# Mamba-style layer with gathered embeddings, selective scan and routed low-rank projection

A Trainium2 kernel in raw Bass, and a series of changes to it. Each change is traced through the code, then its result is given.

Every engine queue runs the same pass loop from b = -1 to nb, 64 steps per pass and 34 in the last, and one pass overlaps three batches: the tail of batch b - 1, the scan of batch b, and the embedding and input projection of batch b + 1. In each scan step GpSimd forms `dBx`, VectorE scans it into `h_sb`, TensorE transposes the states into `hT_ps`, and VectorE accumulates them into `y_acc`. Every sixteen steps `y_back` transposes `y_acc` into `m_ps`, and `gate` reads it into `xcg`. The PSUM buffers `m_ps`, `x_ps` and `fill_ps`, and SBUF buffers such as `h_row` and `hnT`, are shared by several phases, while `xm` and `xmT` are rewritten for every batch. Only counted semaphores order the queues against each other, with wait values computed from the pass and the step.

## The inputs

The reference program's inputs, by name, type and shape:

~~~text
x: int32 [8, 512]
L0_tok_probs: float32 [8]
L0_tok_E_in: float32 [8, 50257, 32]
L0_tok_W_out: float32 [8, 1024, 32]
L0_attn_in_proj_w: float32 [1024, 4096]
L0_attn_conv_w: float32 [2048, 4]
L0_attn_conv_b: float32 [2048]
L0_attn_x_proj_w: float32 [96, 2048]
L0_attn_dt_proj_w: float32 [2048, 64]
L0_attn_dt_bias: float32 [2048]
L0_attn_A_log: float32 [2048, 16]
L0_attn_D_param: float32 [2048]
L0_attn_out_proj_w: float32 [1024, 2048]
L0_attn_dt_ln_w: float32 [64]
L0_attn_B_ln_w: float32 [16]
L0_attn_C_ln_w: float32 [16]
L0_ffn_W: float32 [1024, 1024]
L0_ffn_b: float32 [1024]
L0_ffn_A: float32 [64, 1024]
L0_ffn_B: float32 [1024, 64]
L0_ffn_gate_w: float32 [4, 1024]
L0_ffn_gate_b: float32 [4]
~~~

## The kernel

This version passes the check below. Parts that the changes do not touch are left out, as marked.

~~~python
from contextlib import ExitStack
import concourse.bass as bass
from concourse import mybir
ALU = mybir.AluOpType
ACT = mybir.ActivationFunctionType
AX = mybir.AxisListType
F32 = mybir.dt.float32
I32 = mybir.dt.int32
P = 128
TB = 4
GT = 4
EPS_LN = 1e-5
EPS_RMS = 1e-6
NEWTON = 3
ROOT_OPS = 2 + 4 * NEWTON
NORM_OPS = 4 + ROOT_OPS + 1
STEPS = 64
O_AT = 0
L3_AT = 17
FL_AT = 21
F_AT = 21
ROUTE_T_AT = 24
E0_AT = 12
E1_AT = 20
E2_AT = 29
E3_AT = 31
X_AT = 36
XP_LAG = 5
BC_AT = 57
BCT_AT = 58
DT_AT = 8
DT_AT3 = 60
W_O, W_F, W_I = 0, 16, 24
def z_tiles(s):
    if 52 <= s < 56:
        return [s - 52]
    if 56 <= s < 60:
        return [4 + 2 * (s - 56), 5 + 2 * (s - 56)]
    if 60 <= s < 64:
        return [12 + s - 60]
    return []
def dt_tiles(s):
    g, n = s // 16, s % 16
    if g < 3:
        return [n - DT_AT] if DT_AT <= n < DT_AT + GT else []
    return [2 * (s - DT_AT3), 2 * (s - DT_AT3) + 1] if DT_AT3 <= s < DT_AT3 + 2 else []
def ge(eng, sem, value):
    if isinstance(value, int) and value <= 0:
        return
    eng.wait_ge(sem, value)
class It:
    def __init__(self, b, nb):
# ... lines 53 to 64 left out
    def w_count(self, pos):
        return self.w_base + (pos - self.w_first) // 4
def build(nc, ids, ein, wout, probs_col, w_in, conv_w, conv_b, wx, dtw, dt_bias, a_log, d_par, ln_w,
          w_o, w_f, ag, bt, gate_b, out):
    NB, L, H = out.shape
    DT = conv_w.shape[1]
    KH = H // P
    R = dtw.shape[0]
    N = a_log.shape[2]
    E = wx.shape[2]
    LR = bt.shape[0] - 1
    NR = ag.shape[2] - LR
    GROUPS = DT // GT
    assert GROUPS * N == STEPS and L == TB * P
    h_dram = nc.dram_tensor("h_spill", (NB, L, H), F32, kind="Internal").ap()
    xc_dram = nc.dram_tensor("xc_spill", (NB, DT, P, L), F32, kind="Internal").ap()
    sz_dram = nc.dram_tensor("silu_z_spill", (NB, DT, P, L), F32, kind="Internal").ap()
    y_dram = nc.dram_tensor("y_spill", (NB, DT, P, L), F32, kind="Internal").ap()
    b_dram = nc.dram_tensor("b_rows", (NB, 1, N * L), F32, kind="Internal").ap()
    with ExitStack() as ctx:
        def sb(name, shape, dt=F32):
            return ctx.enter_context(nc.sbuf_tensor(name, shape, dt))
        def psum(name, shape):
            return ctx.enter_context(nc.psum_tensor(name, shape, F32))
        def sem(name):
            return ctx.enter_context(nc.semaphore(name))
        w_ring = sb("w_ring", [P, 4, 1024])
        hnT = sb("hnT", [P, KH, L])
        res = sb("res", [P, TB, H])
        res_flat = res[:, :, :].rearrange("p a b -> p (a b)")
        cz = res_flat[:, 0:2048].rearrange("p (s t) -> p s t", s=4)
        xin = res_flat[:, 2048:2048 + 2 * 516].rearrange("p (s t) -> p s t", s=2)
        q_reg = sb("q_reg", [P, 2048])
        y_in = q_reg[:, :].rearrange("p (s i t) -> p s i t", s=2, i=2)
        lowT = q_reg[:, 0:1024].rearrange("p (b k t) -> p b k t", b=4, k=2)
        hn = q_reg[:, 1024:2048]
        h_row = sb("h_row", [P, H])
        low = sb("low", [P, TB, 256])
        idx = sb("idx", [P, TB], I32)
        wout_sb = sb("wout_sb", [P, 2, H])
        wx_sb = sb("wx_sb", [P, DT, E])
        dtw_sb = sb("dtw_sb", [R, L])
        ag_sb = sb("ag_sb", [P, KH, LR + NR])
        bt_sb = sb("bt_sb", [LR + 1, H])
        dt_sb = sb("dt_sb", [P, 2, GT, L])
        u_sb = sb("u_sb", [P, 2, GT, L])
        sp_tmp = sb("sp_tmp", [P, 2, L])
# ... lines 112 to 142 left out
        m_ps = psum("m_ps", [P, L])
        hT_ps = psum("hT_ps", [P, 2, L])
        w_loaded = [sem(f"w_loaded{j}") for j in range(4)]
        w_used = [sem(f"w_used{j}") for j in range(4)]
        y_loaded = [sem(f"y_loaded{j}") for j in range(2)]
        y_stored = [sem(f"y_stored{j}") for j in range(2)]
        b_loaded = [sem(f"b_loaded{j}") for j in range(4)]
        u_loaded = [sem(f"u_loaded{j}") for j in range(2)]
        cz_stored = [sem(f"cz_stored{j}") for j in range(4)]
        low_loaded = [sem(f"low_loaded{j}") for j in range(TB)]
        xcg_loaded, szg_loaded, dtw_loaded, idx_loaded, res_loaded = (
            sem(n) for n in ("xcg_loaded", "szg_loaded", "dtw_loaded", "idx_loaded", "res_loaded"))
        h_stored, out_stored, b_stored, consts = (sem(n) for n in ("h_stored", "out_stored", "b_stored", "consts"))
        hT_ready, back_mm, dt_mm, o_step, o_mm, l3_mm, fl_mm, rt_mm, f_mm, e1_mm, e2_mm, e3_mm, i_mm, xp_mm, bct_mm = (
            sem(n) for n in ("hT_ready", "back_mm", "dt_mm", "o_step", "o_mm", "l3_mm", "fl_mm", "rt_mm", "f_mm",
                             "e1_mm", "e2_mm", "e3_mm", "i_mm", "xp_mm", "bct_mm"))
        scan_done, stt_done, gate_done, o_added, f_added, conv_done, e2_norm, h2n_done, shifted, routed, bc_done, c_copied = (
            sem(n) for n in ("scan_done", "stt_done", "gate_done", "o_added", "f_added", "conv_done", "e2_norm",
                             "h2n_done", "shifted", "routed", "bc_done", "c_copied"))
# ... lines 162 to 168 left out
        NCONST = 12
        block = ctx.enter_context(nc.Block())
        def run(eng, step, first, last, nb=NB):
            for b in (-1, 0):
                for s in range(STEPS):
                    step(It(b, nb), s)
            with eng.Fori(1, nb - 1) as b:
                for s in range(STEPS):
                    step(It(b, nb), s)
            for b in (nb - 1, nb):
                for s in range(STEPS if b < nb else 34):
                    step(It(b, nb), s)
        @block.sync
        def _(sp):
            def load_w(it, pos, src):
                j, n = pos % 4, it.w_count(pos)
                ge(sp, w_used[j], n)
                sp.dma_start(w_ring[:, j, :], src).then_inc(w_loaded[j], 16)
            def step(it, s):
                bb = it.b - 1
                if it.behind and s < 16:
                    load_w(it, W_O + s, w_o[s])
                    if s == 0:
                        if it.ahead_before:
                            ge(sp, e3_mm, 4 * (it.b + 1))
                        else:
                            ge(sp, o_mm, 2 * bb)
                    kp, p = s % 8, s % 2
                    if s >= 2:
                        sp.wait_ge(o_step, 16 * bb + s - 1)
                    ge(sp, y_stored[p], 16 * (4 * bb + kp // 2 + 1))
                    sp.dma_start(y_in[:, p, :, :], y_dram[bass.ds(bb, 1), 2 * kp:2 * kp + 2, :, :]
                                 .rearrange("o i p t -> p (o i) t")).then_inc(y_loaded[p], 16)
                if it.behind and F_AT <= s < F_AT + 8:
                    load_w(it, W_F + s - F_AT, w_f[s - F_AT])
                if it.ahead and X_AT <= s < X_AT + 16:
                    load_w(it, W_I + s - X_AT, w_in[s - X_AT])
                if it.ahead:
                    for z in z_tiles(s):
                        load_w(it, W_I + 16 + z, w_in[16 + z])
            for dst, src in ((a_sb, a_log), (cw_sb, conv_w), (cb_sb, conv_b), (dtb_sb, dt_bias), (d_sb, d_par),
                             (lnw_sb, ln_w), (gb_sb, gate_b), (pc_sb, probs_col), (wout_sb, wout), (wx_sb, wx),
                             (ag_sb, ag), (bt_sb, bt)):
                sp.dma_start(dst[:], src).then_inc(consts, 16)
            run(sp, step, 0, 0)
        @block.gpsimd
        def _(pool):
            nc.gpsimd.memset(zero_sb[:], 0.0).then_inc(setup_p, 1)
            pool.wait_ge(setup_p, 1)
            nc.gpsimd.affine_select(out=ident[:, :], in_=zero_sb[:, :], compare_op=ALU.not_equal, fill=1.0, base=0,
                                    pattern=[[-1, P]], channel_multiplier=1).then_inc(setup_p, 1)
            nc.gpsimd.memset(xm[:], 1.0).then_inc(setup_p, 1)
            def gather(it, tb):
                bb = it.b + 1
                if tb == 0:
                    pool.wait_ge(idx_loaded, 16 * (bb + 1))
                ge(pool, e1_mm, 4 * bb)
                pool.nop(nofuse=True)
                nc.gpsimd.indirect_dma_start(
                    out=low[:, tb, :], out_offset=None, in_=ein,
                    in_offset=bass.IndirectOffsetOnAxis(ap=idx[:, tb:tb + 1], axis=0)).then_inc(low_loaded[tb], 16)
            def delta(gn, p, i):
                base = 2 * (4 * gn + i)
                pool.wait_ge(dt_evac, 4 * gn + i + 1)
                pool.wait_ge(sp_done, 4 * gn + i + 1)
                pool.nop(nofuse=True)
                nc.gpsimd.tensor_scalar(dt_sb[:, p, i, :], dt_sb[:, p, i, :], 0.0, None, ALU.max).then_inc(dtu_chain, 1)
                pool.wait_ge(dtu_chain, base + 1)
                nc.gpsimd.tensor_tensor(dt_sb[:, p, i, :], dt_sb[:, p, i, :], sp_tmp[:, i % 2, :], ALU.add) \
                    .then_inc(dtu_chain, 1)
                pool.wait_ge(dtu_chain, base + 2)
                if i == 0:
                    pool.wait_ge(u_loaded[p], 8 * (gn - p) + 16)
                nc.gpsimd.tensor_tensor(u_sb[:, p, i, :], u_sb[:, p, i, :], dt_sb[:, p, i, :], ALU.mult) \
                    .then_inc(dtu_done, 1)
            def step(it, s):
                S, g, n = STEPS * it.b + s, s // 16, s % 16
                G = GROUPS * it.b + g
                if it.scan:
                    pool.wait_ge(b_loaded[s % 4], 16 * (16 * it.b + s // 4 + 1))
                    for i in range(GT):
                        if n == 0:
                            pool.wait_ge(dtu_done, 4 * G + i + 1)
                        ge(pool, scan_done, 4 * (S - 1) + i + 1)
                        nc.gpsimd.tensor_tensor(dBx[:, i, :], u_sb[:, g % 2, i, :], b_row[:, s % 4, :], ALU.mult) \
                            .then_inc(mul_done, 1)
                if n in (2, 3) and (it.scan if g else it.scan_before):
                    for i in (2 * (n - 2), 2 * (n - 2) + 1):
                        pool.wait_ge(gate_done, 4 * (G - 1) + i + 1)
                        if i == 0:
                            pool.wait_ge(szg_loaded, 16 * G)
                        nc.gpsimd.tensor_tensor(szg[:, i, :], szg[:, i, :], xcg[:, i, :], ALU.mult).then_inc(yg_done, 1)
                t = s - (2 if g == 3 and n >= 12 else 3)
                if t >= 0 and (it.scan if t // 16 < 3 else it.ahead):
                    for i in dt_tiles(t):
                        delta(GROUPS * it.b + t // 16 + 1, (t // 16 + 1) % 2, i)
                if it.ahead and E0_AT <= s < E0_AT + 2 * TB and (s - E0_AT) % 2 == 0:
                    gather(it, (s - E0_AT) // 2)
            run(pool, step, 0, 0)
        @block.tensor
        def _(pe):
            pe.wait_ge(consts, 16 * NCONST)
            pe.wait_ge(setup_p, 3)
            pe.wait_ge(setup_v, 3)
            def states_transposed(it, s, tb):
                S = STEPS * it.b + s
                if tb == 0:
                    pe.wait_ge(scan_done, 4 * S + 4)
                ge(pe, stt_done, 4 * S + tb - 1)
                for i in range(GT):
                    mm = nc.tensor.transpose(hT_ps[:, tb % 2, i * P:(i + 1) * P],
                                             h_sb[:, s % 2, i, tb * P:(tb + 1) * P], ident[:, :])
                mm.then_inc(hT_ready, 1)
            def y_back(it, s):
                g, G = s // 16, GROUPS * it.b + s // 16
                for i in range(GT):
                    if i == 0:
                        pe.wait_ge(stt_done, 4 * (STEPS * it.b + s))
                        if it.scan and g or it.ahead_before:
                            ge(pe, dt_evac, 4 * G + 4)
                        else:
                            ge(pe, dt_evac, 4 * G)
                        if g == 2 and it.ahead:
                            pe.wait_ge(e3_evac, 4 * (it.b + 1) + s - E3_AT + 1)
                    else:
                        pe.wait_ge(gate_done, 4 * (G - 1) + i)
                    for tb in range(TB):
                        mm = nc.tensor.transpose(m_ps[:, tb * P:(tb + 1) * P], y_acc[:, tb, i * P:(i + 1) * P], ident[:, :])
                    mm.then_inc(back_mm, 1)
            def dt_raw(it, s, i):
                g = s // 16
                gn = GROUPS * it.b + g + 1
                bank = x_ps if g == 3 and i % 2 else m_ps
                if i == 0:
                    pe.wait_ge(dtw_loaded, 16 * (gn + 1))
                    if it.scan:
                        ge(pe, gate_done, 4 * (gn - 1))
                    if g == 1 and it.ahead:
                        pe.wait_ge(e1_evac, 4 * (it.b + 1) + 4)
                    if g == 2 and it.ahead:
                        pe.wait_ge(e3_evac, 4 * (it.b + 1) + 4)
                    if g == 3:
                        pe.wait_ge(bct_evac, it.b + 2)
# ... lines 312 to 317 left out
            def out_rows(it, s, m):
# ... lines 319 to 331 left out
                if m == 7:
                    mm.then_inc(w_used[s % 4], 1)
                    pe.wait_ge(w_used[s % 4], it.w_count(W_O + s) + 1)
                    pe.sem_inc(o_step, 1)
                    if kp == 7:
                        pe.sem_inc(o_mm, 1)
            def dense_rows(it, s, m):
                bb, t = it.b - 1, s - F_AT
                half, kp, i, tb = t // 4, t % 4, m // 4, m % 4
                if m == 0:
                    pe.wait_ge(w_loaded[t % 4], 16 * (it.w_count(W_F + t) + 1))
                if half == 1 and kp == 0 and i == 0:
                    pe.wait_ge(f_added, 8 * bb + tb + 1)
                mm = nc.tensor.matmul(fill_ps[:, tb, :], hnT[:, 2 * kp + i, tb * P:(tb + 1) * P],
                                      w_ring[:, t % 4, i * L:(i + 1) * L], start=(kp == 0 and i == 0), stop=False)
                if m == 7:
                    mm.then_inc(w_used[t % 4], 1)
            def low_rank_rows(it, half):
                bb = it.b - 1
                pe.wait_ge(rt_evac, bb + 1)
                for tb in range(TB):
                    mm = nc.tensor.matmul(fill_ps[:, tb, :], xmT[:, tb * P:(tb + 1) * P], bt_sb[:, half * L:(half + 1) * L],
                                          start=False, stop=True)
                mm.then_inc(f_mm, 1)
            def in_rows(it, e, part, parts):
                bb, j = it.b + 1, e % 4
                per = KH // parts
                if part == 0:
# ... lines 360 to 365 left out
                    if e == 0:
                        pe.wait_ge(e3_evac, 4 * bb + 4)
                for k in range(part * per, (part + 1) * per):
                    mm = nc.tensor.matmul(fill_ps[:, j, :], w_ring[:, j, k * P:(k + 1) * P], hnT[:, k, :],
                                          start=(k == 0), stop=(k == KH - 1))
                if part == parts - 1:
                    mm.then_inc(i_mm, 1)
                    pe.wait_ge(i_mm, 32 * bb + e + 1)
                    pe.sem_inc(w_used[j], 1)
            def embed_rows(it, tb, part):
# ... lines 376 to 386 left out
                if part % 2 == 0:
# ... lines 388 to 390 left out
                    if half == 1:
                        mm.then_inc(e2_mm, 1)
            def fill(it, s, part):
                if it.behind and s < 16:
# ... lines 395 to 409 left out
            def before(it, s):
                bb = it.b - 1
                if it.behind and L3_AT <= s < L3_AT + TB:
# ... lines 413 to 418 left out
                    for k in range(KH):
                        mm = nc.tensor.transpose(fill_ps[:, 2 * (tb % 2) + k // 4, (k % 4) * P:(k % 4 + 1) * P],
                                                 h_row[:, k * P:(k + 1) * P], ident[:, :])
                    mm.then_inc(l3_mm, 1)
                if it.behind and s == FL_AT:
                    pe.wait_ge(l3_evac, 4 * bb + 4)
                    if it.ahead_before:
                        pe.wait_ge(dt_evac, 16 * it.b + 4)
                    for tb in range(TB):
                        for k in range(KH):
                            mm = nc.tensor.matmul(x_ps[:, tb * (LR + NR):(tb + 1) * (LR + NR)],
                                                  hnT[:, k, tb * P:(tb + 1) * P], ag_sb[:, k, :],
                                                  start=(k == 0), stop=(k == KH - 1))
                    mm.then_inc(fl_mm, 1)
                if it.behind and s == ROUTE_T_AT:
                    pe.wait_ge(routed, bb + 1)
                    for tb in range(TB):
                        mm = nc.tensor.transpose(x_ps[0:LR + 1, tb * P:(tb + 1) * P], xm[:, tb, :], ident[:, :])
                    mm.then_inc(rt_mm, 1)
                bb = it.b + 1
                if it.ahead and E1_AT <= s < E1_AT + TB:
                    tb = s - E1_AT
                    if tb == 0:
                        if it.scan:
                            pe.wait_ge(gate_done, 16 * it.b + 4)
                    else:
                        pe.wait_ge(e1_evac, 4 * bb + tb)
                    pe.wait_ge(low_loaded[tb], 16 * (bb + 1))
                    for k in range(2):
                        mm = nc.tensor.transpose(m_ps[:, k * P:(k + 1) * P], low[:, tb, k * P:(k + 1) * P], ident[:, :])
                    mm.then_inc(e1_mm, 1)
                if it.ahead and E3_AT <= s < E3_AT + TB:
                    tb = s - E3_AT
                    pe.wait_ge(e2_norm, 4 * bb + tb + 1)
                    if tb == 0:
                        if it.scan:
                            pe.wait_ge(dt_evac, 16 * it.b + 12)
                        else:
                            pe.wait_ge(e1_evac, 4 * bb + 4)
                        if it.behind:
                            pe.wait_ge(rt_evac, it.b)
                    else:
                        pe.wait_ge(e3_evac, 4 * bb + tb)
                    if s == 33 and it.scan:
                        pe.wait_ge(gate_done, 16 * it.b + 8)
                    for k in range(KH):
                        mm = nc.tensor.transpose((x_ps if k < 4 else m_ps)[:, (k % 4) * P:(k % 4 + 1) * P],
                                                 hn[:, k * P:(k + 1) * P], ident[:, :])
                    mm.then_inc(e3_mm, 1)
                e = s - X_AT - XP_LAG
                if it.ahead and 0 <= e < 16:
                    pe.wait_ge(silu_done, 16 * bb + e + 1)
                    for tb in range(TB):
                        mm = nc.tensor.matmul(x_ps[:, tb * E:(tb + 1) * E], cz[:, e % 4, tb * P:(tb + 1) * P],
                                              wx_sb[:, e, :], start=(e == 0 and tb == 0), stop=(e == 15),
                                              skip_group_check=True)
                    mm.then_inc(xp_mm, 1)
                if it.ahead and s == BCT_AT:
                    pe.wait_ge(bc_done, bb + 1)
                    if it.scan:
                        pe.wait_ge(gate_done, 16 * it.b + 12)
                    for tb in range(TB):
                        mm = nc.tensor.transpose(m_ps[0:R + N, tb * P:(tb + 1) * P], bcn[:, tb, 0:R + N], ident[:, :])
                    mm.then_inc(bct_mm, 1)
                if it.scan if s // 16 < 3 else it.ahead:
                    for i in dt_tiles(s):
                        dt_raw(it, s, i)
            def step(it, s):
                before(it, s)
                for tb in range(TB):
                    if it.scan:
                        states_transposed(it, s, tb)
                    fill(it, s, tb)
                    if tb == 1 and s % 16 == 0 and (it.scan if s else it.scan_before):
                        y_back(it, s)
                if it.behind and s in (F_AT + 3, F_AT + 7):
                    low_rank_rows(it, (s - F_AT) // 4)
            run(pe, step, 0, 0)
        @block.vector
        def _(dve):
            dve.wait_ge(consts, 16 * NCONST)
            dve.wait_ge(setup_a, 1)
            nc.vector.tensor_scalar(a_sb[:], a_sb[:], -1.0, None, ALU.mult).then_inc(setup_v, 1)
            for k in range(2):
                nc.vector.tensor_scalar(wout_sb[:, k, :], wout_sb[:, k, :], pc_sb[:, k:k + 1], None, ALU.mult) \
                    .then_inc(setup_v, 1)
            def linked(chain, at, ins):
                ins.then_inc(chain, 1)
                dve.wait_ge(chain, at)
            def accumulate(it, s, tb):
                S, n = STEPS * it.b + s - 1, (s - 1) % 16
                dve.wait_ge(hT_ready, 4 * S + tb + 1)
                if n == 0:
                    nc.vector.tensor_scalar(y_acc[:, tb, :], hT_ps[:, tb % 2, :], c_now[:, tb, n:n + 1], None, ALU.mult) \
                        .then_inc(stt_done, 1)
                else:
                    dve.wait_ge(stt_done, 4 * (S - 1) + tb + 1)
                    nc.vector.scalar_tensor_tensor(out=y_acc[:, tb, :], in0=hT_ps[:, tb % 2, :],
                                                   scalar=c_now[:, tb, n:n + 1], in1=y_acc[:, tb, :],
                                                   op0=ALU.mult, op1=ALU.add).then_inc(stt_done, 1)
            def gate(it, s, i):
                G = GROUPS * it.b + s // 16 - 1
                gp = (s // 16 - 1) % GROUPS
                dve.wait_ge(back_mm, 4 * G + i + 1)
                if i == 0:
                    dve.wait_ge(xcg_loaded, 16 * (G + 1))
                nc.vector.scalar_tensor_tensor(out=xcg[:, i, :], in0=xcg[:, i, :], scalar=d_sb[:, 4 * gp + i:4 * gp + i + 1],
                                               in1=m_ps[:, :], op0=ALU.mult, op1=ALU.add).then_inc(gate_done, 1)
            def inverse_root(v, y, tmp, chain, at):
                linked(chain, at + 1, nc.vector.tensor_scalar(tmp.bitcast(I32), v.bitcast(I32), 1, None,
                                                              ALU.arith_shift_right))
                linked(chain, at + 2, nc.vector.tensor_scalar(y.bitcast(I32), tmp.bitcast(I32), -1.0, float(0x5F3759DF),
                                                              ALU.mult, ALU.add))
                for k in range(NEWTON):
                    linked(chain, at + 4 * k + 3, nc.vector.tensor_tensor(tmp, y, y, ALU.mult))
                    linked(chain, at + 4 * k + 4, nc.vector.tensor_tensor(tmp, tmp, v, ALU.mult))
                    linked(chain, at + 4 * k + 5, nc.vector.tensor_scalar(tmp, tmp, -0.5, 1.5, ALU.mult, ALU.add))
                    linked(chain, at + 4 * k + 6, nc.vector.tensor_tensor(y, y, tmp, ALU.mult))
            def layernorm(src0, src1, dst, chain, base, last):
                linked(chain, base + 1, nc.vector.bn_stats(stats[:, 0, :], src0))
                linked(chain, base + 2, nc.vector.bn_stats(stats[:, 1, :], src1))
                dve.nop(nofuse=True)
                linked(chain, base + 3, nc.vector.bn_aggr(mv[:, :], stats[:, :, :].rearrange("p a b -> p (a b)")))
                linked(chain, base + 4, nc.vector.tensor_scalar(mv[:, 1:2], mv[:, 1:2], EPS_LN, None, ALU.add))
                inverse_root(mv[:, 1:2], rstd[:, :], rtmp[:, 0:1], chain, base + 4)
                nc.vector.tensor_scalar(dst[:, 0:L], src0, mv[:, 0:1], rstd[:, 0:1], ALU.subtract, ALU.mult) \
                    .then_inc(chain, 1)
                nc.vector.tensor_scalar(dst[:, L:2 * L], src1, mv[:, 0:1], rstd[:, 0:1], ALU.subtract, ALU.mult) \
                    .then_inc(last, 1)
                dve.wait_ge(chain, base + NORM_OPS)
            def embed_norm(it, tb):
                bb = it.b + 1
                dve.wait_ge(e2_mm, 4 * bb + tb + 1)
                if tb == 0 and it.behind:
                    dve.wait_ge(o_mm, 2 * it.b)
                ge(dve, e3_mm, 4 * bb + tb)
                ge(dve, e2_norm, 4 * bb + tb)
                bank = 2 * (tb % 2)
                layernorm(fill_ps[:, bank, :], fill_ps[:, bank + 1, :], hn, e_chain, NORM_OPS * (4 * bb + tb), e2_norm)
            def second_norm(it, tb):
                bb = it.b - 1
                if tb:
                    dve.wait_ge(l3_mm, 4 * bb + tb)
                elif it.ahead_before:
                    dve.wait_ge(i_mm, 32 * (it.b + 1))
                else:
                    dve.wait_ge(l3_mm, 4 * bb)
                if tb == 0:
                    dve.wait_ge(o_added, 8 * bb + 8)
                    dve.wait_ge(h_stored, 64 * it.b if not it.ahead_before else 64 * (it.b + 1))
                layernorm(res[:, tb, 0:L], res[:, tb, L:2 * L], h_row, l_chain, NORM_OPS * (4 * bb + tb), h2n_done)
            def add_rows(it, half, done, mm):
                bb = it.b - 1
                dve.wait_ge(mm, 2 * bb + half + 1)
                if half == 0:
                    dve.wait_ge(res_loaded, 16 * (bb + 1))
                for tb in range(TB):
                    nc.vector.tensor_tensor(res[:, tb, half * L:(half + 1) * L], res[:, tb, half * L:(half + 1) * L],
                                            fill_ps[:, tb, :], ALU.add).then_inc(done, 1)
# ... lines 578 to 596 left out
            def scores(it):
                bb, base = it.b - 1, 2 * (it.b - 1)
                x = x_ps[:, 0:TB * (LR + NR)].rearrange("p (b c) -> p b c", b=TB)
                dve.wait_ge(fl_mm, bb + 1)
                linked(sh_chain, base + 1, nc.vector.tensor_tensor(route[:, 0, :, :], x[:, :, LR:LR + NR], gb_sb[:, :, :],
                                                                   ALU.add))
                linked(sh_chain, base + 2, nc.vector.tensor_reduce(route1[:, 0, :], route[:, 0, :, :], AX.X, ALU.max))
                nc.vector.tensor_tensor(route[:, 0, :, :], route[:, 0, :, :],
                                        route1[:, 0, :].unsqueeze(2).to_broadcast([P, TB, NR]), ALU.subtract) \
                    .then_inc(shifted, 1)
            def choose(it):
                bb, base = it.b - 1, 10 * (it.b - 1)
                x = x_ps[:, 0:TB * (LR + NR)].rearrange("p (b c) -> p b c", b=TB)
                ex, pr, mk = route[:, 1, :, :], route[:, 0, :, :], route[:, 2, :, :]
                total, top, inv = route1[:, 1, :], route1[:, 2, :], route1[:, 3, :]
                at = [base]
                def then(ins):
                    at[0] += 1
                    linked(rt_chain, at[0], ins)
                dve.wait_ge(exp_scores, bb + 1)
                then(nc.vector.tensor_reduce(total, ex, AX.X, ALU.add))
                then(nc.vector.reciprocal(inv, total))
                then(nc.vector.tensor_tensor(pr, ex, inv.unsqueeze(2).to_broadcast([P, TB, NR]), ALU.mult))
                then(nc.vector.tensor_reduce(top, pr, AX.X, ALU.max))
                then(nc.vector.reciprocal(inv, top))
                then(nc.vector.tensor_tensor(mk[:, :, 0], top, inv, ALU.mult))
                then(nc.vector.tensor_tensor(ex, pr, top.unsqueeze(2).to_broadcast([P, TB, NR]), ALU.is_lt))
                for r in range(1, NR):
                    then(nc.vector.tensor_tensor(mk[:, :, r], mk[:, :, r - 1], ex[:, :, r - 1], ALU.mult))
                if it.ahead_before:
                    dve.wait_ge(i_mm, 32 * (it.b + 1))
                else:
                    dve.wait_ge(rt_mm, bb)
                lo = 0
                for r, hi in enumerate((8, 16, 32, 64)):
                    ins = nc.vector.tensor_tensor(xm[:, :, lo:hi], x[:, :, lo:hi],
                                                  mk[:, :, r:r + 1].to_broadcast([P, TB, hi - lo]), ALU.mult)
                    lo = hi
                ins.then_inc(routed, 1)
            def project_norms(it):
                bb, base = it.b + 1, (5 + ROOT_OPS) * (it.b + 1)
                x = x_ps[:, 0:TB * E].rearrange("p (b c) -> p b c", b=TB)
# ... lines 639 to 657 left out
            def step(it, s):
                S, n = STEPS * it.b + s, s % 16
                last = it.scan if s else it.scan_before
                gates = n == 1 and (it.scan if s > 16 else it.scan_before)
                for i in range(GT):
                    if it.scan:
                        dve.wait_ge(exp_done, 4 * S + i + 1)
                        dve.wait_ge(mul_done, 4 * S + i + 1)
                        if i == 0:
                            ge(dve, hT_ready, 4 * (S - 1))
                        nc.vector.tensor_tensor_scan(h_sb[:, s % 2, i, :], dA[:, s % 2, i, :], dBx[:, i, :], 0.0,
                                                     ALU.mult, ALU.add).then_inc(scan_done, 1)
                    if gates:
                        gate(it, s, i)
                    elif last:
                        accumulate(it, s, i)
                if gates and last:
                    for tb in range(TB):
                        accumulate(it, s, tb)
                if it.behind and s in (8, 16):
                    add_rows(it, s // 8 - 1, o_added, o_mm)
                if it.behind and 16 <= s < 16 + TB:
                    second_norm(it, s - 16)
                if it.behind and s == FL_AT + 1:
                    scores(it)
                if it.behind and s == FL_AT + 2:
                    choose(it)
                if it.behind and s in (F_AT + 4, F_AT + 8):
                    add_rows(it, (s - F_AT) // 4 - 1, f_added, f_mm)
                if it.ahead and E2_AT < s <= E2_AT + TB:
                    embed_norm(it, s - E2_AT - 1)
                if it.ahead and X_AT + 2 <= s < X_AT + 18:
                    conv(it, s - X_AT - 2)
                if it.ahead and s == BC_AT:
                    project_norms(it)
                if s == 0 and it.scan:
                    if it.scan_before:
                        dve.wait_ge(stt_done, 4 * S)
                    dve.wait_ge(bc_done, it.b + 1)
                    nc.vector.tensor_copy(c_now[:, :, :], bcn[:, :, R + N:E]).then_inc(c_copied, 1)
                    dve.wait_ge(c_copied, it.b + 1)
            run(dve, step, 0, 0)
        @block.scalar
        def _(act):
            act.wait_ge(consts, 16 * NCONST)
            nc.scalar.activation(a_sb[:], a_sb[:], ACT.Exp).then_inc(setup_a, 1)
            act.wait_ge(setup_v, 3)
            def softplus_parts(gn, g, i, bank):
                p, base, tmp = (g + 1) % 2, 2 * (4 * gn + i), sp_tmp[:, i % 2, :]
                ct = 4 * ((g + 1) % GROUPS) + i
                act.wait_ge(dt_mm, 4 * gn + i + 1)
                nc.scalar.activation(dt_sb[:, p, i, :], bank[:, :], ACT.Identity, bias=dtb_sb[:, ct:ct + 1]) \
                    .then_inc(dt_evac, 1)
                act.wait_ge(dt_evac, 4 * gn + i + 1)
                ge(act, dtu_done, 4 * gn + i - 1)
                nc.scalar.activation(tmp, dt_sb[:, p, i, :], ACT.Abs).then_inc(sp_chain, 1)
# ... lines 714 to 717 left out
            def b_broadcast(b, s):
                S, n, j = STEPS * b + s, s % 16, s % 4
                if s == 0:
                    act.wait_ge(b_stored, 16 * (b + 1))
                ge(act, mul_done, 4 * (S - 3))
                act.dma_start(b_row[:, j, :], b_dram[bass.ds(b, 1), 0, n * L:(n + 1) * L].to_broadcast([P, L])) \
                    .then_inc(b_loaded[j], 16)
            def step(it, s):
                S, g, n = STEPS * it.b + s, s // 16, s % 16
                G = GROUPS * it.b + g
# ... lines 728 to 738 left out
                    b_broadcast(it.b + 1, s + 2 - STEPS)
                bb = it.b - 1
                if it.behind and s == 4:
                    if it.ahead_before:
                        for j in range(4):
                            act.wait_ge(cz_stored[j], 16 * 8 * (it.b + 1))
                    act.dma_start(res[:, :, :], h_dram[bass.ds(bb, 1), :, :].rearrange("o (b p) h -> p (o b) h", p=P)) \
                        .then_inc(res_loaded, 16)
                if it.ahead and s == 8:
                    for tb in range(TB):
                        ge(act, low_loaded[tb], 16 * (it.b + 1))
                    act.dma_start(idx[:, :], ids[bass.ds(it.b + 1, 1), :, :].rearrange("o p c -> p (o c)")) \
                        .then_inc(idx_loaded, 16)
                if n == 2 and (it.scan if g < 3 else it.ahead):
                    gn, gi = G + 1, (g + 1) % GROUPS
                    bn = it.b if g < 3 else it.b + 1
                    ge(act, dt_mm, 4 * gn)
                    act.dma_start(dtw_sb[:, :], dtw[:, gi * L:(gi + 1) * L]).then_inc(dtw_loaded, 16)
                    ge(act, mul_done, 64 * (gn - 1))
                    for j in range(4):
                        act.wait_ge(cz_stored[j], 16 * (8 * bn + gi + 1))
                    act.dma_start(u_sb[:, gi % 2, :, :], xc_dram[bass.ds(bn, 1), 4 * gi:4 * gi + 4, :, :]
                                  .rearrange("o i p t -> p (o i) t")).then_inc(u_loaded[gi % 2], 16)
                if n == 14 and it.scan:
                    for p in range(2):
# ... lines 764 to 777 left out
                if it.behind and L3_AT + 1 <= s < L3_AT + 1 + TB:
                    tb = s - L3_AT - 1
                    act.wait_ge(l3_mm, 4 * bb + tb + 1)
                    if tb == 0 and it.ahead_before:
                        act.wait_ge(i_mm, 32 * (it.b + 1))
                    for k in range(2):
                        ins = nc.scalar.activation(hnT[:, 4 * k:4 * k + 4, tb * P:(tb + 1) * P],
                                                   fill_ps[:, 2 * (tb % 2) + k, :].rearrange("p (k t) -> p k t", k=4),
                                                   ACT.Copy)
                    ins.then_inc(l3_evac, 1)
                if it.behind and s == FL_AT + 2:
                    act.wait_ge(shifted, bb + 1)
                    nc.scalar.activation(route[:, 1, :, :], route[:, 0, :, :], ACT.Exp).then_inc(exp_scores, 1)
                if it.behind and s == ROUTE_T_AT + 1:
                    act.wait_ge(rt_mm, bb + 1)
                    if it.ahead_before:
                        act.wait_ge(i_mm, 32 * (it.b + 1))
                    else:
                        act.wait_ge(f_mm, 2 * bb)
                    nc.scalar.activation(xmT[:, :], x_ps[0:LR + 1, :], ACT.Copy).then_inc(rt_evac, 1)
                if it.behind and s == F_AT + 9:
                    act.wait_ge(f_added, 8 * bb + 8)
                    act.dma_start(out[bass.ds(bb, 1), :, :].rearrange("o (b p) h -> p (o b) h", p=P), res[:, :, :]) \
                        .then_inc(out_stored, 16)
                bb = it.b + 1
                if it.ahead and E1_AT + 2 <= s < E1_AT + 2 + TB:
                    tb = s - E1_AT - 2
                    act.wait_ge(e1_mm, 4 * bb + tb + 1)
                    if tb == 0 and it.behind:
                        act.wait_ge(o_mm, 2 * it.b)
                    nc.scalar.activation(lowT[:, tb, :, :], m_ps[:, 0:2 * P].rearrange("p (k t) -> p k t", k=2), ACT.Copy) \
                        .then_inc(e1_evac, 1)
                if it.ahead and E3_AT + 2 <= s < E3_AT + 2 + TB:
                    tb = s - E3_AT - 2
                    act.wait_ge(e3_mm, 4 * bb + tb + 1)
                    if tb == 0:
                        if it.behind:
                            act.wait_ge(f_mm, 2 * it.b)
                        elif it.ahead_before:
                            act.wait_ge(i_mm, 32 * (it.b + 1))
                    for k, bank in enumerate((x_ps, m_ps)):
                        ins = nc.scalar.activation(hnT[:, 4 * k:4 * k + 4, tb * P:(tb + 1) * P],
                                                   bank[:, :].rearrange("p (k t) -> p k t", k=4), ACT.Copy)
                    ins.then_inc(e3_evac, 1)
                if it.ahead and E2_AT + 2 <= s < E2_AT + 2 + TB:
                    tb = s - E2_AT - 2
                    act.wait_ge(e2_norm, 4 * bb + tb + 1)
                    ge(act, h_stored, 16 * (4 * bb + tb))
                    if tb == 0:
                        if it.behind:
                            act.wait_ge(l3_mm, 4 * it.b)
                        ge(act, bc_done, bb)
                    for k in range(2):
                        ins = nc.scalar.activation(h_row[:, k * L:(k + 1) * L], fill_ps[:, 2 * (tb % 2) + k, :], ACT.Copy)
                    ins.then_inc(e2_copied, 1)
                    act.wait_ge(e2_copied, 4 * bb + tb + 1)
                    act.dma_start(h_dram[bass.ds(bb, 1), tb * P:(tb + 1) * P, :].rearrange("o p h -> (o p) h"), h_row[:, :]) \
                        .then_inc(h_stored, 16)
                e = s - X_AT - 2
                if it.ahead and 0 <= e < 16:
                    act.wait_ge(i_mm, 32 * bb + e + 1)
                    if e < 2:
                        if it.behind:
# ... lines 841 to 853 left out
                if exists:
                    for z in z_tiles(t):
                        act.wait_ge(i_mm, 32 * bz + 16 + z + 1)
                        act.wait_ge(cz_stored[z % 4], 16 * (8 * bz + 4 + z // 4))
                        if z < 4:
# ... lines 859 to 863 left out
                if it.ahead and s == BCT_AT + 1:
                    act.wait_ge(bct_mm, bb + 1)
                    if it.scan:
                        act.wait_ge(dt_mm, 4 * (GROUPS * it.b + 3) + 4)
                        act.wait_ge(b_stored, 16 * bb)
                    nc.scalar.activation(dtB[:, :], m_ps[0:R + N, :], ACT.Copy).then_inc(bct_evac, 1)
                    act.wait_ge(bct_evac, bb + 1)
                    act.dma_start(b_dram[bass.ds(bb, 1), 0, :].rearrange("o (n t) -> (o n) t", n=N), dtB[R:R + N, :]) \
# ... lines 872 to 879 left out
def kernel(**inputs):
# ... lines 881 to 908 left out
    for name, v in laid.items():
        arrays[name] = _np.ascontiguousarray(v)
        args.append(nc.dram_tensor(name, v.shape, _mybir.dt.from_np(v.dtype), kind="ExternalInput").ap())
    out = nc.dram_tensor("out", (8, 512, h), _mybir.dt.from_np(_np.dtype("float32")), kind="ExternalOutput").ap()
# ... lines 913 to 916 left out
~~~

## The check

Each version is built for the chip and then run in the instruction-level simulator with its race detector on. The run must end, and the outputs must be finite and agree with the reference within bounds. A version can fail by a data race (a PSUM bank conflict among them), a semaphore race, a deadlock, NaN or inf, wrong values, a read of memory that it has not written, or a refusal by the build. The simulator fills memory that was never written with NaN and refuses most reads of bytes that still belong to an earlier tile.

## Change 1, to the kernel above

~~~diff
--- before.py
+++ after.py
@@ -459,7 +459,7 @@
                             pe.wait_ge(rt_evac, it.b)
                     else:
                         pe.wait_ge(e3_evac, 4 * bb + tb)
-                    if s == 33 and it.scan:
+                    if tb == 3 and it.scan:
                         pe.wait_ge(gate_done, 16 * it.b + 8)
                     for k in range(KH):
                         mm = nc.tensor.transpose((x_ps if k < 4 else m_ps)[:, (k % 4) * P:(k % 4 + 1) * P],
@@ -557,12 +557,7 @@
                 layernorm(fill_ps[:, bank, :], fill_ps[:, bank + 1, :], hn, e_chain, NORM_OPS * (4 * bb + tb), e2_norm)
             def second_norm(it, tb):
                 bb = it.b - 1
-                if tb:
-                    dve.wait_ge(l3_mm, 4 * bb + tb)
-                elif it.ahead_before:
-                    dve.wait_ge(i_mm, 32 * (it.b + 1))
-                else:
-                    dve.wait_ge(l3_mm, 4 * bb)
+                ge(dve, l3_mm, 4 * bb + tb)
                 if tb == 0:
                     dve.wait_ge(o_added, 8 * bb + 8)
                     dve.wait_ge(h_stored, 64 * it.b if not it.ahead_before else 64 * (it.b + 1))
~~~

The change moves the `gate_done` wait among the E3 transposes from step 33 to `tb == 3`, and makes `second_norm` wait on `l3_mm` for every `tb`, dropping its `i_mm` branch. Two things are to be checked: whether `gate` has read `m_ps` from `y_back` before the `tb == 2` transposes overwrite it, and whether all earlier readers of `h_row` are finished when `second_norm` writes it.

`E3_AT` is 31, so the `tb == 2` transposes stand at step 33. `y_back` wrote `m_ps` at step 32, and its `i == 3` part waited for `gate_done` at 16·b + 7, so only the fourth gate is open. Still in step 32, `states_transposed` for `tb == 2` waits for `stt_done` at 4·S + 1 with S = 64·b + 32. That count comes from DVE step 33, where the `if gates and last:` loop issues `accumulate` behind all four gates. The Trainium skill's page "PSUM — Partial Sum Buffer" calls VectorE's queue strict FIFO, so the fourth gate has read `m_ps` before step 33 begins.

`h_row` has two printed readers. The L3 transposes add four `l3_mm` per batch, so `4 * bb + tb` covers every earlier batch and the blocks of this batch before `tb`. The DMAs into `h_dram` add 64 to `h_stored` per batch, and the kept wait asks for the full count of all stores issued before step 16. Both readers are finished when `second_norm` writes.

Verdict: it passes the check.

Result: the version passed the check.

## Change 2, on top of change 1

~~~diff
--- before.py
+++ after.py
@@ -189,10 +189,9 @@
                 if it.behind and s < 16:
                     load_w(it, W_O + s, w_o[s])
                     if s == 0:
+                        ge(sp, o_mm, 2 * bb)
                         if it.ahead_before:
                             ge(sp, e3_mm, 4 * (it.b + 1))
-                        else:
-                            ge(sp, o_mm, 2 * bb)
                     kp, p = s % 8, s % 2
                     if s >= 2:
                         sp.wait_ge(o_step, 16 * bb + s - 1)
@@ -607,7 +606,7 @@
                 at = [base]
                 def then(ins):
                     at[0] += 1
-                    linked(rt_chain, at[0], ins)
+                    linked(rt_chain, at[0] if isinstance(at[0], int) else at[0], ins)
                 dve.wait_ge(exp_scores, bb + 1)
                 then(nc.vector.tensor_reduce(total, ex, AX.X, ALU.add))
                 then(nc.vector.reciprocal(inv, total))
@@ -618,10 +617,7 @@
                 then(nc.vector.tensor_tensor(ex, pr, top.unsqueeze(2).to_broadcast([P, TB, NR]), ALU.is_lt))
                 for r in range(1, NR):
                     then(nc.vector.tensor_tensor(mk[:, :, r], mk[:, :, r - 1], ex[:, :, r - 1], ALU.mult))
-                if it.ahead_before:
-                    dve.wait_ge(i_mm, 32 * (it.b + 1))
-                else:
-                    dve.wait_ge(rt_mm, bb)
+                ge(dve, rt_mm, bb)
                 lo = 0
                 for r, hi in enumerate((8, 16, 32, 64)):
                     ins = nc.vector.tensor_tensor(xm[:, :, lo:hi], x[:, :, lo:hi],
@@ -785,10 +781,7 @@
                     nc.scalar.activation(route[:, 1, :, :], route[:, 0, :, :], ACT.Exp).then_inc(exp_scores, 1)
                 if it.behind and s == ROUTE_T_AT + 1:
                     act.wait_ge(rt_mm, bb + 1)
-                    if it.ahead_before:
-                        act.wait_ge(i_mm, 32 * (it.b + 1))
-                    else:
-                        act.wait_ge(f_mm, 2 * bb)
+                    ge(act, f_mm, 2 * bb)
                     nc.scalar.activation(xmT[:, :], x_ps[0:LR + 1, :], ACT.Copy).then_inc(rt_evac, 1)
                 if it.behind and s == F_AT + 9:
                     act.wait_ge(f_added, 8 * bb + 8)
~~~

The change applies the `o_mm` wait in every pass, replaces the branched waits in `choose` and before the `xmT` copy by `rt_mm` and `f_mm`, and rewords `then`. Two things are to be checked: whether `rt_mm` at `bb` covers every earlier read of `xm` before `choose` overwrites it, and whether `f_mm` at `2 * bb` covers every earlier read of `xmT` before the copy.

`choose` writes `xm` at step 23, and the printed reader is the group of four transposes at `ROUTE_T_AT`, step 24, whose last one adds 1 to `rt_mm`. Pass b works on batch `bb` = b - 1, so `bb` batches came before and together give `rt_mm` = `bb`. The Trainium skill's page "TensorE: Matmul & The Clock Gate" states that matmuls start and complete in program order, so the fourth transpose vouches for the other three. This pass's transposes wait for `routed` at `bb + 1`, which `choose` raises afterwards, so the awaited count never depends on them.

`xmT` is read by `low_rank_rows` at steps 24 and 28, one `f_mm` per call on the last of four matmuls. Two per batch make `2 * bb` all earlier reads; this pass's calls wait for `rt_evac` at `bb + 1`, behind the copy. The scalar queue keeps its `i_mm` wait at step 18.

On the sync queue `2 * bb` of `o_mm` counts only earlier passes, and both arms in `then` are `at[0]`.

Verdict: it passes the check.

Result: the version passed the check.

## Change 3, on top of change 1

~~~diff
--- before.py
+++ after.py
@@ -459,7 +459,7 @@
                             pe.wait_ge(rt_evac, it.b)
                     else:
                         pe.wait_ge(e3_evac, 4 * bb + tb)
-                    if tb == 3 and it.scan:
+                    if s == 33 and it.scan:
                         pe.wait_ge(gate_done, 16 * it.b + 8)
                     for k in range(KH):
                         mm = nc.tensor.transpose((x_ps if k < 4 else m_ps)[:, (k % 4) * P:(k % 4 + 1) * P],
@@ -618,10 +618,7 @@
                 then(nc.vector.tensor_tensor(ex, pr, top.unsqueeze(2).to_broadcast([P, TB, NR]), ALU.is_lt))
                 for r in range(1, NR):
                     then(nc.vector.tensor_tensor(mk[:, :, r], mk[:, :, r - 1], ex[:, :, r - 1], ALU.mult))
-                if it.ahead_before:
-                    dve.wait_ge(i_mm, 32 * (it.b + 1))
-                else:
-                    dve.wait_ge(rt_mm, bb)
+                ge(dve, rt_mm, bb)
                 lo = 0
                 for r, hi in enumerate((8, 16, 32, 64)):
                     ins = nc.vector.tensor_tensor(xm[:, :, lo:hi], x[:, :, lo:hi],
~~~

The change puts the `gate_done` wait before the E3 transposes back at step 33, and makes `choose` wait on `rt_mm` alone instead of branching between `i_mm` and `rt_mm`. Two things are to be checked: whether `rt_mm` at `bb` orders the earlier transposes of `xm` before its rewrite, and whether the step-33 wait can be met by a `gate` that does not itself wait on those transposes.

The printed readers of `xm` are the four transposes at step 24, and the last one adds 1 to `rt_mm`. Before pass b rewrites `xm` at step 23, `bb` = b - 1 batches have been routed, so `rt_mm` at `bb` is the complete count. TensorE matmuls complete in program order, so the fourth transpose's increment stands for all four. The transposes of this pass come after `routed` reaches `bb + 1`, which `choose` itself raises, so the wait cannot turn on itself.

At step 33 the tensor queue asks for `gate_done` at 16·b + 8. The four gates of DVE step 33 wait for `back_mm` at 16·b + 5 to 16·b + 8, all raised by `y_back` in step 32, ahead of these transposes. Moreover `states_transposed` for `tb == 2` in step 32 already waits for `stt_done` at 4·S + 1, S = 64·b + 32, which `accumulate` raises behind all four gates in the strict FIFO vector queue. The tensor queue therefore reaches step 33 only with the awaited count present, and the line blocks nothing.

Verdict: it passes the check.

Result: the version passed the check.

## Change 4, on top of change 2

~~~diff
--- before.py
+++ after.py
@@ -606,7 +606,7 @@
                 at = [base]
                 def then(ins):
                     at[0] += 1
-                    linked(rt_chain, at[0] if isinstance(at[0], int) else at[0], ins)
+                    linked(rt_chain, at[0], ins)
                 dve.wait_ge(exp_scores, bb + 1)
                 then(nc.vector.tensor_reduce(total, ex, AX.X, ALU.add))
                 then(nc.vector.reciprocal(inv, total))
@@ -736,8 +736,8 @@
                     act.dma_start(res[:, :, :], h_dram[bass.ds(bb, 1), :, :].rearrange("o (b p) h -> p (o b) h", p=P)) \
                         .then_inc(res_loaded, 16)
                 if it.ahead and s == 8:
-                    for tb in range(TB):
-                        ge(act, low_loaded[tb], 16 * (it.b + 1))
+                    ge(act, low_loaded[0], 16 * 2 * (it.b + 1))
+                    ge(act, low_loaded[1], 16 * 2 * (it.b + 1))
                     act.dma_start(idx[:, :], ids[bass.ds(it.b + 1, 1), :, :].rearrange("o p c -> p (o c)")) \
                         .then_inc(idx_loaded, 16)
                 if n == 2 and (it.scan if g < 3 else it.ahead):
~~~

The change simplifies an argument in `then` and replaces the four `low_loaded` waits before the `idx` load by waits on entries 0 and 1 at doubled counts. Two things are to be checked: whether the gathers issued by then raise `low_loaded[0]` and `low_loaded[1]` to the awaited values, and whether all four gathers have finished reading `idx` before the load overwrites it.

`low` still has four slots, and `gather` adds 16 to `low_loaded[tb]`, so each entry rises by 16 per batch, not 32. In pass -1 the awaited value is 0 and `ge` returns. The gathers of that pass leave `low_loaded[0]` at 16. In pass 0 the scalar queue stands at step 8 and asks for 16 · 2 · 1 = 32.

The missing 16 can only come from `gather(it, 0)` at step 12 of pass 0 on the Pool queue. With `bb` = 1 that call first waits for `idx_loaded` at 32. Pass -1 raised `idx_loaded` to 16, and the second 16 belongs to the `idx` load directly behind the scalar queue's wait. The scalar queue waits for the gather, and the gather waits for the load the scalar queue has not issued.

Reads of `idx` are not the trouble: in the previous pass the scalar queue waited for `e1_mm` for all four blocks, each transposed after its own `low_loaded[tb]` wait. The circle closes in pass 0, at `low_loaded[0]`.

Verdict: it deadlocks.

Result: the version deadlocked.

~~~text
DeadlockException: Deadlock detected!
simulate(): machine quiescent with 29 timeline(s) still parked — deadlock:
  core 0 I-12917: parked on SemWait { wait: SyncWait { sync_type: semaphore, id: 171, ant_name: Some("exp_done"), wait_mode: sem_ge_imm, wait_value: Some(37), wait_reg: None }, receive_overhead_ns: 11 }
  core 0 I-133: parked on SemWait { wait: SyncWait { sync_type: semaphore, id: 104, ant_name: Some("w_used0"), wait_mode: sem_ge_imm, wait_value: Some(9), wait_reg: None }, receive_overhead_ns: 0 }
  core 0 I-20956: parked on SemWait { wait: SyncWait { sync_type: semaphore, id: 122, ant_name: Some("low_loaded0"), wait_mode: sem_ge_imm, wait_value: Some(32), wait_reg: None }, receive_overhead_ns: 4 }
[cut]
~~~

## Change 5, on top of change 2

~~~diff
--- before.py
+++ after.py
@@ -458,7 +458,7 @@
                             pe.wait_ge(rt_evac, it.b)
                     else:
                         pe.wait_ge(e3_evac, 4 * bb + tb)
-                    if tb == 3 and it.scan:
+                    if s == 33 and it.scan:
                         pe.wait_ge(gate_done, 16 * it.b + 8)
                     for k in range(KH):
                         mm = nc.tensor.transpose((x_ps if k < 4 else m_ps)[:, (k % 4) * P:(k % 4 + 1) * P],
@@ -556,7 +556,12 @@
                 layernorm(fill_ps[:, bank, :], fill_ps[:, bank + 1, :], hn, e_chain, NORM_OPS * (4 * bb + tb), e2_norm)
             def second_norm(it, tb):
                 bb = it.b - 1
-                ge(dve, l3_mm, 4 * bb + tb)
+                if tb:
+                    dve.wait_ge(l3_mm, 4 * bb + tb)
+                elif it.ahead_before:
+                    dve.wait_ge(i_mm, 32 * (it.b + 1))
+                else:
+                    dve.wait_ge(l3_mm, 4 * bb)
                 if tb == 0:
                     dve.wait_ge(o_added, 8 * bb + 8)
                     dve.wait_ge(h_stored, 64 * it.b if not it.ahead_before else 64 * (it.b + 1))
@@ -606,7 +611,7 @@
                 at = [base]
                 def then(ins):
                     at[0] += 1
-                    linked(rt_chain, at[0] if isinstance(at[0], int) else at[0], ins)
+                    linked(rt_chain, at[0], ins)
                 dve.wait_ge(exp_scores, bb + 1)
                 then(nc.vector.tensor_reduce(total, ex, AX.X, ALU.add))
                 then(nc.vector.reciprocal(inv, total))
~~~

The change restores the step-33 `gate_done` wait and the branched `i_mm` or `l3_mm` wait in `second_norm`, and simplifies an argument in `then`. Two things are to be checked: whether `i_mm` reaches `32 * (it.b + 1)` without needing the `second_norm` that awaits it, and whether `gate` has read `m_ps` before the E3 transposes at step 33 write it.

`second_norm` first runs at DVE step 16, where the restored branch asks for `i_mm` at `32 * (it.b + 1)`. At step 8 the same queue passed `res_loaded` at `16 * (bb + 1)` in `add_rows`. The scalar queue issues that load at step 4, after every `cz_stored[j]` has reached 128·(b + 1). The printed waits count eight stores per slot and batch, and the last of slot 3 is z = 15, handled behind `i_mm` at 32·b + 32. So the count is present before `second_norm` asks.

It also covers `h_row`: `in_rows` for `e == 0` waits for `e3_evac` at `4 * bb + 4`, and the E3 transposes stand behind the same pass's L3 transposes in a queue whose matmuls complete in order. `h_stored` covers the DMAs.

At step 33 `gate_done` at 16·b + 8 names the fourth gate, so all four `gate` reads of `m_ps` are over. The wait is met: step 32's `states_transposed` for `tb == 2` needs `stt_done` from an `accumulate` queued behind those gates. The edit in `then` leaves `at[0]` as it was.

Verdict: it passes the check.

Result: the version passed the check.

## Change 6, on top of change 2

~~~diff
--- before.py
+++ after.py
@@ -22,8 +22,8 @@
 ROUTE_T_AT = 24
 E0_AT = 12
 E1_AT = 20
-E2_AT = 29
-E3_AT = 31
+E2_AT = 28
+E3_AT = 30
 X_AT = 36
 XP_LAG = 5
 BC_AT = 57
@@ -99,7 +99,7 @@
         lowT = q_reg[:, 0:1024].rearrange("p (b k t) -> p b k t", b=4, k=2)
         hn = q_reg[:, 1024:2048]
         h_row = sb("h_row", [P, H])
-        low = sb("low", [P, TB, 256])
+        low = sb("low", [P, 2, 256])
         idx = sb("idx", [P, TB], I32)
         wout_sb = sb("wout_sb", [P, 2, H])
         wx_sb = sb("wx_sb", [P, DT, E])
@@ -149,7 +149,7 @@
         b_loaded = [sem(f"b_loaded{j}") for j in range(4)]
         u_loaded = [sem(f"u_loaded{j}") for j in range(2)]
         cz_stored = [sem(f"cz_stored{j}") for j in range(4)]
-        low_loaded = [sem(f"low_loaded{j}") for j in range(TB)]
+        low_loaded = [sem(f"low_loaded{j}") for j in range(2)]
         xcg_loaded, szg_loaded, dtw_loaded, idx_loaded, res_loaded = (
             sem(n) for n in ("xcg_loaded", "szg_loaded", "dtw_loaded", "idx_loaded", "res_loaded"))
         h_stored, out_stored, b_stored, consts = (sem(n) for n in ("h_stored", "out_stored", "b_stored", "consts"))
@@ -221,11 +221,11 @@
                 bb = it.b + 1
                 if tb == 0:
                     pool.wait_ge(idx_loaded, 16 * (bb + 1))
-                ge(pool, e1_mm, 4 * bb)
+                ge(pool, e1_mm, 4 * bb + tb - 1)
                 pool.nop(nofuse=True)
                 nc.gpsimd.indirect_dma_start(
-                    out=low[:, tb, :], out_offset=None, in_=ein,
-                    in_offset=bass.IndirectOffsetOnAxis(ap=idx[:, tb:tb + 1], axis=0)).then_inc(low_loaded[tb], 16)
+                    out=low[:, tb % 2, :], out_offset=None, in_=ein,
+                    in_offset=bass.IndirectOffsetOnAxis(ap=idx[:, tb:tb + 1], axis=0)).then_inc(low_loaded[tb % 2], 16)
             def delta(gn, p, i):
                 base = 2 * (4 * gn + i)
                 pool.wait_ge(dt_evac, 4 * gn + i + 1)
@@ -237,7 +237,7 @@
                     .then_inc(dtu_chain, 1)
                 pool.wait_ge(dtu_chain, base + 2)
                 if i == 0:
-                    pool.wait_ge(u_loaded[p], 8 * (gn - p) + 16)
+                    pool.wait_ge(u_loaded[p], 16 * ((gn - p) // 2 + 1) if isinstance(gn, int) else 8 * (gn - p) + 16)
                 nc.gpsimd.tensor_tensor(u_sb[:, p, i, :], u_sb[:, p, i, :], dt_sb[:, p, i, :], ALU.mult) \
                     .then_inc(dtu_done, 1)
             def step(it, s):
@@ -257,12 +257,16 @@
                         if i == 0:
                             pool.wait_ge(szg_loaded, 16 * G)
                         nc.gpsimd.tensor_tensor(szg[:, i, :], szg[:, i, :], xcg[:, i, :], ALU.mult).then_inc(yg_done, 1)
-                t = s - (2 if g == 3 and n >= 12 else 3)
-                if t >= 0 and (it.scan if t // 16 < 3 else it.ahead):
-                    for i in dt_tiles(t):
-                        delta(GROUPS * it.b + t // 16 + 1, (t // 16 + 1) % 2, i)
-                if it.ahead and E0_AT <= s < E0_AT + 2 * TB and (s - E0_AT) % 2 == 0:
-                    gather(it, (s - E0_AT) // 2)
+                for lag in (3,):
+                    t = s - lag
+                    src, exists = (t, (it.scan if t // 16 < 3 else it.ahead)) if t >= 0 else \
+                        (t + STEPS, it.ahead_before)
+                    if exists:
+                        for i in dt_tiles(src):
+                            gn = GROUPS * it.b + src // 16 + 1 - (GROUPS if t < 0 else 0)
+                            delta(gn, (src // 16 + 1) % 2, i)
+                if it.ahead and E0_AT <= s < E0_AT + 4 * 3 and (s - E0_AT) % 3 == 0:
+                    gather(it, (s - E0_AT) // 3)
             run(pool, step, 0, 0)
         @block.tensor
         def _(pe):
@@ -288,7 +292,7 @@
                         else:
                             ge(pe, dt_evac, 4 * G)
                         if g == 2 and it.ahead:
-                            pe.wait_ge(e3_evac, 4 * (it.b + 1) + s - E3_AT + 1)
+                            pe.wait_ge(e3_evac, 4 * (it.b + 1) + 3)
                     else:
                         pe.wait_ge(gate_done, 4 * (G - 1) + i)
                     for tb in range(TB):
@@ -442,9 +446,9 @@
                             pe.wait_ge(gate_done, 16 * it.b + 4)
                     else:
                         pe.wait_ge(e1_evac, 4 * bb + tb)
-                    pe.wait_ge(low_loaded[tb], 16 * (bb + 1))
+                    pe.wait_ge(low_loaded[tb % 2], 16 * (2 * bb + tb // 2 + 1))
                     for k in range(2):
-                        mm = nc.tensor.transpose(m_ps[:, k * P:(k + 1) * P], low[:, tb, k * P:(k + 1) * P], ident[:, :])
+                        mm = nc.tensor.transpose(m_ps[:, k * P:(k + 1) * P], low[:, tb % 2, k * P:(k + 1) * P], ident[:, :])
                     mm.then_inc(e1_mm, 1)
                 if it.ahead and E3_AT <= s < E3_AT + TB:
                     tb = s - E3_AT
@@ -606,7 +610,7 @@
                 at = [base]
                 def then(ins):
                     at[0] += 1
-                    linked(rt_chain, at[0] if isinstance(at[0], int) else at[0], ins)
+                    linked(rt_chain, at[0], ins)
                 dve.wait_ge(exp_scores, bb + 1)
                 then(nc.vector.tensor_reduce(total, ex, AX.X, ALU.add))
                 then(nc.vector.reciprocal(inv, total))
@@ -736,8 +740,8 @@
                     act.dma_start(res[:, :, :], h_dram[bass.ds(bb, 1), :, :].rearrange("o (b p) h -> p (o b) h", p=P)) \
                         .then_inc(res_loaded, 16)
                 if it.ahead and s == 8:
-                    for tb in range(TB):
-                        ge(act, low_loaded[tb], 16 * (it.b + 1))
+                    ge(act, low_loaded[0], 16 * 2 * (it.b + 1))
+                    ge(act, low_loaded[1], 16 * 2 * (it.b + 1))
                     act.dma_start(idx[:, :], ids[bass.ds(it.b + 1, 1), :, :].rearrange("o p c -> p (o c)")) \
                         .then_inc(idx_loaded, 16)
                 if n == 2 and (it.scan if g < 3 else it.ahead):
~~~

The change halves `low` and `low_loaded` to two slots, respaces the gathers, moves E2 and E3 one step earlier, and gives every `delta` a lag of three steps, carried into the next pass. Two things are to be checked: whether each `e1_mm` count awaited in `gather` is reachable without later Pool work, and whether every `delta` is issued before the Pool queue waits for its `dtu_done`.

Gather 2 sits at Pool step 18 and waits for `e1_mm` at `4 * bb + 1`, raised at tensor step 20. In pass -1 nothing is scanned and the count arrives. In a scanning pass, tensor step 20 lies behind step 19's `scan_done`, which needs `mul_done` from Pool step 19, queued after the gather. That is a fault from pass 0, step 18 on, but an earlier one stops the kernel first.

`dt_tiles` puts tiles 0 and 1 of the next batch at step 60 and tiles 2 and 3 at step 61. With a lag of 3, pass -1 issues `delta` for tiles 0 and 1 at step 63, leaving `dtu_done` at 2. Tiles 2 and 3 fall to step 0 of pass 0, through `t` = -3.

In that step the multiply loop stands before the lag loop. With G = 0 it waits for `dtu_done` at 1, then 2, then 3 for `i == 2`. The increment to 3 belongs to the `delta` for tile 2, later in the same Pool queue. Pool waits for work queued behind its own wait, so scan step 0 never completes.

Verdict: it deadlocks.

Result: the version deadlocked.

~~~text
DeadlockException: Deadlock detected!
simulate(): machine quiescent with 41 timeline(s) still parked — deadlock:
  core 0 I-12724: parked on SemWait { wait: SyncWait { sync_type: semaphore, id: 169, ant_name: Some("exp_done"), wait_mode: sem_ge_imm, wait_value: Some(3), wait_reg: None }, receive_overhead_ns: 11 }
  core 0 I-133: parked on SemWait { wait: SyncWait { sync_type: semaphore, id: 104, ant_name: Some("w_used0"), wait_mode: sem_ge_imm, wait_value: Some(9), wait_reg: None }, receive_overhead_ns: 0 }
  core 0 I-20871: parked on SemWait { wait: SyncWait { sync_type: semaphore, id: 184, ant_name: Some("dtu_done"), wait_mode: sem_ge_imm, wait_value: Some(3), wait_reg: None }, receive_overhead_ns: 8 }
[cut]
~~~

## Change 7, to the kernel above

~~~diff
--- before.py
+++ after.py
@@ -790,10 +790,7 @@
                     nc.scalar.activation(route[:, 1, :, :], route[:, 0, :, :], ACT.Exp).then_inc(exp_scores, 1)
                 if it.behind and s == ROUTE_T_AT + 1:
                     act.wait_ge(rt_mm, bb + 1)
-                    if it.ahead_before:
-                        act.wait_ge(i_mm, 32 * (it.b + 1))
-                    else:
-                        act.wait_ge(f_mm, 2 * bb)
+                    ge(act, f_mm, 2 * bb)
                     nc.scalar.activation(xmT[:, :], x_ps[0:LR + 1, :], ACT.Copy).then_inc(rt_evac, 1)
                 if it.behind and s == F_AT + 9:
                     act.wait_ge(f_added, 8 * bb + 8)
~~~

The change makes the scalar queue wait on `f_mm` at `2 * bb` before the `xmT` copy in every pass, replacing a branch that waited on `i_mm` when `it.ahead_before` held. Two things are to be checked: whether that `f_mm` count covers every earlier matmul that reads `xmT`, and whether later scalar-queue accesses remain ordered without the removed `i_mm` wait.

`xmT` is written by the `ACT.Copy` at step `ROUTE_T_AT + 1` = 25, and its printed readers are the matmuls of `low_rank_rows`, called after steps 24 and 28. Each call adds one `f_mm` on the last of four matmuls, so a batch adds two. Pass b handles batch `bb` = b - 1, and the `bb` batches before it give `2 * bb`. The Trainium skill's page "TensorE: Matmul & The Clock Gate" states that matmuls complete in program order, so the count covers all four reads of each call. This pass's calls wait for `rt_evac` at `bb + 1`, raised by the copy, so the new wait never depends on them.

The removed wait asked for `i_mm` at `32 * (it.b + 1)` under `it.ahead_before`. The same queue asks for the same value under the same condition at step `L3_AT + 1` = 18, before the first `hnT` copy. Step 25 comes later in that queue, and the count has already been reached. Every later scalar access keeps that order, and `rt_mm` at `bb + 1` still guards the `x_ps` read.

Verdict: it passes the check.

Result: the version passed the check.

## Change 8, to the kernel above

~~~diff
--- before.py
+++ after.py
@@ -623,10 +623,7 @@
                 then(nc.vector.tensor_tensor(ex, pr, top.unsqueeze(2).to_broadcast([P, TB, NR]), ALU.is_lt))
                 for r in range(1, NR):
                     then(nc.vector.tensor_tensor(mk[:, :, r], mk[:, :, r - 1], ex[:, :, r - 1], ALU.mult))
-                if it.ahead_before:
-                    dve.wait_ge(i_mm, 32 * (it.b + 1))
-                else:
-                    dve.wait_ge(rt_mm, bb)
+                ge(dve, rt_mm, bb)
                 lo = 0
                 for r, hi in enumerate((8, 16, 32, 64)):
                     ins = nc.vector.tensor_tensor(xm[:, :, lo:hi], x[:, :, lo:hi],
~~~

The change makes `choose` wait on `rt_mm` at `bb` in every pass before writing `xm`, replacing a branch that waited on `i_mm` when `it.ahead_before` held. Two things are to be checked: whether that `rt_mm` count covers every earlier transpose that reads `xm`, and whether the vector queue's later accesses remain ordered without the removed `i_mm` wait.

`choose` writes `xm` at step `FL_AT + 2` = 23. The printed reader is the loop of four transposes at `ROUTE_T_AT`, step 24, and `mm.then_inc(rt_mm, 1)` sits on the last of them. One increment per batch and `bb` = b - 1 earlier batches make `bb` the full count of earlier reads. TensorE matmuls, transposes among them, complete in program order, so the last increment covers the first three. The transposes of the current pass wait for `routed` at `bb + 1`, which `choose` raises after writing, so `rt_mm` at `bb` is reachable without them.

The dropped branch asked for `i_mm` at `32 * (it.b + 1)` under `it.ahead_before`. `second_norm` for `tb == 0` asks for that same value under that same condition at DVE step 16. Step 23 comes after it in the same queue, so every vector instruction from `choose` on already stands behind the count. The `x_ps` operand of `choose` is written by the same matmuls as the one that `scores` read after its wait for `fl_mm` at `bb + 1`, so no access loses its order.

Verdict: it passes the check.

Result: the version passed the check.
